# A change to a kernel

A Trainium2 kernel in Tile. Each change is traced through the code before it is run; then its result is given, and at the end why.

## The inputs

The reference program's inputs, by name, type and shape:

~~~text
L0_attn_x: float32 [8, 1024, 256]
L0_attn_Mq: float32 [256, 512]
L0_attn_Mk: float32 [256, 512]
L0_attn_Mv: float32 [256, 256]
L0_ffn_w_gate: float32 [704, 256]
L0_ffn_w_up: float32 [704, 256]
L0_ffn_w_down: float32 [256, 704]
L1_attn_w_qkv: float32 [256, 768]
L1_attn_b_qkv: float32 [768]
L1_attn_g_q: float32 [16]
L1_attn_be_q: float32 [16]
L1_attn_g_k: float32 [16]
L1_attn_be_k: float32 [16]
L1_attn_w_proj: float32 [256, 256]
L1_attn_b_proj: float32 [256]
L1_ffn_W: float32 [256, 256]
L1_ffn_b: float32 [256]
L1_ffn_R: float32 [8, 256]
L1_ffn_A: float32 [8, 16, 256]
L1_ffn_B: float32 [8, 256, 16]
~~~

## The kernel

This version passes the check below. Parts that the changes do not touch are left out, as marked.

~~~python
from contextlib import ExitStack, contextmanager
import concourse.bass as bass
import concourse.tile as tile
from concourse import mybir
from concourse.masks import make_identity
from concourse._compat import with_exitstack
F32 = mybir.dt.float32
I32 = mybir.dt.int32
AF = mybir.ActivationFunctionType
ALU = mybir.AluOpType
AX = mybir.AxisListType
PSUM = bass.MemoryType.PSUM
P = 128
PE, DVE, ACT, POOL, DMA, FREE = range(6)
AGAIN, DONE = "again", "done"
def work(*a):
    return tuple(zip(a[::2], a[1::2]))
# ... lines 18 to 20 left out
        self.free = [0.0] * 4
# ... lines 22 to 33 left out
    def next_bank(self):
        return self.banks[(self.turn + 1) % len(self.banks)]
    def read_bank(self, end):
        self.banks[self.taken.pop(0)] = end
    def run(self, ops, ready=0.0, free=None):
        free = self.free if free is None else free
        t, then = ready, 0.0
        for e, us in ops:
            if e == FREE:
                t, then = 0.0, ready
                continue
            if e != DMA:
                t = max(t, free[e])
            t += us
            if e != DMA:
                free[e] = t
            t = max(t + (self.late[e] if e < DMA else 0.0), then)
        return t
class Thread:
    def __init__(self, clock, gen, at=0.0):
        self.clock, self.gen = clock, gen
        self.over = False
        self.at = at
# ... lines 57 to 86 left out
        e, free = self.engine(), self.clock.free
# ... lines 88 to 96 left out
        self.at = max(self.at, c.run(self.item, max(self.at, c.now)))
# ... lines 98 to 100 left out
class Streams:
    def __init__(self, clock, gens, width):
        self.clock, self.todo, self.live, self.width = clock, list(gens), [], width
        self.at = 0.0
    def over(self):
        for t in self.live:
            if t.over:
                self.at = max(self.at, t.at)
        self.live = [t for t in self.live if not t.over]
        return not self.todo and not self.live
    def ready(self):
        while not self.over():
            while self.todo and len(self.live) < self.width:
                self.live.append(Thread(self.clock, self.todo.pop(0)))
            for t in self.live:
                yield from t.ready()
            if not any(t.over for t in self.live):
                return
# ... lines 119 to 123 left out
    def plan(self, first, last, keep=False, ahead=0):
        self.first, self.last, self.keep = first, last, keep
        self.begun = self.left
# ... lines 127 to 134 left out
def interleave(clock, main, sides, pace=0.0, least=1.5):
    sides = sorted(sides, key=lambda s: s.last)
    urgent = sorted(sides, key=lambda s: s.rank)
    step, left = -1, 0.0
    for spent, *slack, late in main:
        clock.tick += 1
        clock.aside = False
# ... lines 142 to 154 left out
        def fits(s, t, more):
# ... lines 156 to 160 left out
            free = list(clock.free)
            free[PE] = max(free[PE], clock.now)
            clock.run(t.item, t.at, free)
            now = max(free[PE], clock.now + more) + late * s.late(step)
# ... lines 165 to 168 left out
        for with_pe in (False, True, False):
            while True:
                more = 0.0
                if room > 0:
                    ready = sum(t.pe() for _, t in threads() if t.engine() == PE)
                    more = min(room, ready)
# ... lines 175 to 193 left out
def finish(clock, side, *others):
    while not side.thread.over:
        finish_one(clock, side, *others)
def finish_one(clock, side, *others):
    found = [(t.start(), side, t) for t in side.thread.ready()]
    found += [(t.start() + 2.0, s, t) for s in others for t in s.thread.ready()]
    clock.tick += 1
    if found:
        _, s, t = min(found, key=lambda f: f[0])
        clock.aside = True
        s.go(t)
        clock.idle = 0
    else:
        clock.free[PE] += 0.2
# ... lines 208 to 214 stand in the diff
    tc: tile.TileContext,
    x_in: bass.AP,
    mq: bass.AP,
    mk: bass.AP,
    mv: bass.AP,
    w_gate: bass.AP,
    w_up: bass.AP,
    w_down: bass.AP,
    w_qkv: bass.AP,
    b_qkv: bass.AP,
    g_q: bass.AP,
    be_q: bass.AP,
    g_k: bass.AP,
# ... lines 228 to 236 left out
):
    nc = tc.nc
    B, C, D = x_in.shape
    NT = C // P
    KD = D // P
    H0, K0 = 8, 64
    V0 = D // H0
    NPR = H0 // 2
    FF = w_gate.shape[0]
    BLK = 16
    FCH = [(i * P, min(P, FF - i * P)) for i in range((FF + P - 1) // P)]
    NF = len(FCH)
    HALF = FF // 2
    H1, HD = 16, 16
    NG, HG = 4, 4
    W = HG * HD
    E = ffn_rT.shape[1]
    ER = ffn_aT.shape[1]
# ... lines 255 to 267 stand in the diff
        spare[kind] += n
    @contextmanager
    def banks(pairs, singles):
        with tc.tile_pool(name="banks", bufs=1, space=PSUM, reuse_waits="tile") as pool:
            rings["u"] = [pool.tile([P, 2, 512], F32, name=f"pair{i}") for i in range(pairs)]
            rings["m"] = [pool.tile([P, 512], F32, name=f"bank{i}") for i in range(singles)]
            clock.set_banks(singles)
            yield
    def psum_m():
        return rings["m"][clock.take_bank()]
    def flat(t):
        return t.rearrange("p a b -> p (a b)")
# ... lines 280 to 300 stand in the diff
    ident = const.tile([P, P], F32, name="ident")
    make_identity(nc, ident)
    neg_half = const.tile([P, 2], F32, name="neg_half")
    nc.vector.memset(neg_half, -0.5)
    floor = const.tile([P, 1], F32, name="floor")
    nc.vector.memset(floor, 1e-12)
# ... lines 307 to 320 stand in the diff
        nc.gpsimd.tensor_scalar(
            y.bitcast(I32), v.bitcast(I32), -0.5, float(0x5F3759DF), ALU.mult, ALU.add
        )
        for _ in range(3):
            nc.gpsimd.tensor_tensor(t, y, y, ALU.mult)
            nc.gpsimd.tensor_tensor(t, t, v, ALU.mult)
            nc.gpsimd.tensor_scalar(t, t, -0.5, 1.5, ALU.mult, ALU.add)
            nc.gpsimd.tensor_tensor(y, y, t, ALU.mult)
        return y
    def normalised(dst, x, name):
        yield work(DVE, 1.06, POOL, 1.6)
        stats = work_pool.tile([P, 2, 6], F32, tag="ln_stats", name=f"st_{name}", bufs=4)
        mv = work_pool.tile([P, 2, 2], F32, tag="ln_mv", name=f"mv_{name}", bufs=4)
# ... lines 334 to 336 left out
        rstd = work_pool.tile([P, 2], F32, tag="ln_rstd", name=f"rs_{name}", bufs=4)
# ... lines 338 to 343 left out
        for i in range(2):
            nc.scalar.activation(
                dst[:, i, :], x[:, i, :], AF.Identity,
                bias=shift[:, i : i + 1], scale=rstd[:, i : i + 1],
            )
    def normalised_T(dst, x, name, row=None, held=False):
        if not held:
            yield from hold("w2")
        xn = w2([P, 2, D], f"xn_{name}")
        yield from normalised(xn, x, name)
        yield work(PE, 0.44, ACT, 0.5)
        pt = psum_m().rearrange("p (c t) -> p c t", c=KD)
        for i in range(2):
            for c in range(KD):
                nc.tensor.transpose(
                    pt[:, c, i * P : (i + 1) * P], xn[:, i, c * P : (c + 1) * P], ident
                )
        nc.scalar.copy(dst, pt)
        if not held:
            drop("w2")
        if row is not None:
# ... lines 365 to 373 stand in the diff
                yield from hold("w2", 2)
                yield work(DMA, 3.5)
                part = w2([P, 2, D], f"xp_{name}_{t0}")
                nc.sync.dma_start(
                    out=part,
                    in_=x[t0 * P : (t0 + 2) * P, :].rearrange("(n p) d -> p n d", p=P),
                )
            else:
                part = x[:, t0 : t0 + 2, :]
            held = len(x.shape) == 2
            yield from normalised_T(
                xnT[:, :, t0 * P : (t0 + 2) * P], part, f"{name}_{t0}", row, held
# ... lines 386 to 389 left out
            res["tiles"] += 2
        yield Streams(clock, [two(t0) for t0 in range(0, NT, 2)], width)
    def fp4(t, n, rows, name, exact=False):
# ... lines 393 to 397 left out
        def small(tag):
            return work_pool.tile([P, 64], F32, tag=f"q_{tag}", name=f"q_{tag}_{name}", bufs=4)
# ... lines 400 to 403 left out
        nc.vector.tensor_reduce(s_, blocks, AX.X, ALU.max, apply_absolute_value=True)
# ... lines 405 to 420 left out
        nc.vector.scalar_tensor_tensor(
            blocks, blocks, 1.0 - 2.0**-22, spread(rec), ALU.mult, ALU.mult
        )
        yield work(ACT, n / 1000)
        nc.scalar.activation(K, T, AF.Abs, scale=2.0**22)
        big = 1.5 * 2.0**22
        yield work(DVE, n / 850)
        nc.vector.scalar_tensor_tensor(T, K, big, T, ALU.max, ALU.add)
        yield work(POOL, n / 140)
        nc.gpsimd.tensor_scalar(K, K, big, None, ALU.max)
        nc.gpsimd.tensor_tensor(T, T, K, ALU.subtract)
        nc.gpsimd.tensor_tensor(blocks, blocks, spread(sc), ALU.mult)
        drop("q")
# ... lines 434 to 439 stand in the diff
            xnT = res["xnT"]
            if b == 0:
                yield from first_block()
            for t2 in range(0, NT, 2):
                while res["tiles"] < t2 + 2:
                    yield AGAIN
                yield work(PE, 1.71, ACT, 0.5)
                pv = psum_m()
                for i in range(2):
                    t = t2 + i
                    for c in range(KD):
                        nc.tensor.matmul(
                            pv[:, i * D : (i + 1) * D],
                            xnT[:, c, t * P : (t + 1) * P],
                            mv_sb[:, c, :],
                            start=(c == 0),
                            stop=(c == KD - 1),
                        )
                nc.scalar.copy(v[:, t2 : t2 + 2, :].rearrange("p t d -> p (t d)"), pv)
            while b == 1 and blocks[0] < NT - 1:
                yield AGAIN
            if b > 0:
                yield from first_block()
        def first_block():
            yield from hold("w2", 3)
            for i in (1, 0):
# ... lines 466 to 472 stand in the diff
        w = mk_sb if which else mq_sb
        pp = psum_m()
        ppv = pp.rearrange("p (r t) -> p r t", r=NPR)
        for pr in range(NPR):
            for c in range(KD):
                nc.tensor.matmul(
                    ppv[:, pr, :],
                    w[:, c, pr * P : (pr + 1) * P],
                    xnT[:, c, blk * P : (blk + 1) * P],
                    start=(c == 0),
                    stop=(c == KD - 1),
                )
        dst = w2([P, NPR, P], f"qk0_{b}_{blk}_{which}")
        res[blk, which] = dst
        if which == 0:
            nc.scalar.activation(dst, ppv, AF.Copy, scale=1.0 / float(K0) ** 0.5)
        else:
            nc.scalar.copy(dst, ppv)
            other = w2([P, NPR, P], f"qk0_{b}_{blk}_2")
# ... lines 492 to 496 left out
    def attention0(b, res, sides, halves=False, begin=None):
# ... lines 498 to 502 left out
        pairs, done_at = [0.0, 0.0], {}
        def scores(n):
            blk, j = divmod(n, H0)
            q = res[blk, 0]
            s = rings["u"][n % 2]
            for hi in range(2):
                r = slice(hi * K0, (hi + 1) * K0)
                k = res[blk, 1 if j % 2 == hi else 2]
                nc.tensor.matmul(
                    s[:, hi, :],
                    k[r, j // 2, :],
                    q[r, :, :],
                    start=True,
                    stop=True,
                )
            clock.free[PE] = max(clock.now, pairs[n % 2])
            t = clock.run(work(PE, 0.96, DVE, 1.14, ACT, 1.2), clock.now)
            pairs[n % 2] = done_at[n, "ex"] = t
            nm = work_pool.tile([P, 1], F32, tag="nm0", name=f"nm0_{b}_{n}", bufs=4)
            nc.vector.tensor_reduce(nm, s, AX.XY, ALU.max, negate=True)
            ex = w_ex(f"ex0_{b}_{n}")
            z = work_pool.tile([P, 1], F32, tag="z0", name=f"z0_{b}_{n}", bufs=4)
            nc.scalar.activation(ex, s, AF.Exp, bias=nm, accum_out=z)
            exs[n], zs[n] = ex, z
# ... lines 527 to 534 left out
        def values(n):
            blk, j = divmod(n, H0)
            p, t = divmod(blk, 2)
            clock.run(work(PE, 0.5), done_at[n, "vz"])
            if n % (2 * H0) == 0:
                acc[p] = acc_bank.rearrange("p (t h n) -> p t h n", t=2, h=2)
            po, ex, vz = acc[p], exs.pop(n), vzs.pop(n)
            for h in range(H0):
                nc.tensor.matmul(
                    po[(h % 4) * V0 : (h % 4 + 1) * V0, t, h // 4, :],
                    vz[:, h, :],
                    ex[:, h % 2, (h // 2) * P : (h // 2 + 1) * P],
                    start=(j == 0 and h < 4),
                    stop=(j == H0 - 1),
                    skip_group_check=True,
                )
        def finish(p):
            oT = work_pool.tile([P, 512], F32, tag="oT", name=f"oT0_{b}_{p}", bufs=1)
            nc.scalar.copy(oT, acc[p].rearrange("p t h n -> p (t h n)"))
            there = clock.run(work(ACT, 0.5), clock.now + 0.25)
            def rest():
                pt = psum_m()
                clock.read_bank(clock.run(work(PE, 0.6, DVE, 0.6), there))
                for i in range(4):
                    nc.tensor.transpose(
                        pt[:, i * P : (i + 1) * P], oT[:, i * P : (i + 1) * P], ident
                    )
                two = x[:, 2 * p : 2 * p + 2, :].rearrange("p t d -> p (t d)")
                nc.vector.tensor_tensor(two, two, pt, ALU.add)
                ready[b] = 2 * p + 2
# ... lines 565 to 569 left out
        rest = None
# ... lines 571 to 573 left out
        for n in range(0, N, 2):
# ... lines 575 to 578 left out
            spent = 0.0
# ... lines 580 to 592 left out
            if halves:
                yield spent, *ROOM[0]
                spent = 0.0
            else:
                yield None, *ROOM[0]
            if carry:
                carry.pop(0)()
                spent += 0.5
            if rest is not None:
                rest()
                rest = None
                spent += 0.5
            if n >= 2:
                rest = before(n)
# ... lines 607 to 612 stand in the diff
    wuT = const.tile([P, KD, FF], F32, name="wuT")
    wdT = const.tile([P, NF, D], F32, name="wdT")
    def prepare_fp4_weights():
        def rows_of(src, dst, nm, i0, i1):
            n = i1 - i0
            r0, rows = FCH[i0]
            yield from hold("w4")
            yield from hold("w3")
            yield work(DMA, 3.0)
            wq = w4([P, 2 * D], f"{nm}_{i0}")
            nc.sync.dma_start(
                out=wq[:rows, : n * D].rearrange("p (i d) -> p i d", d=D),
# ... lines 625 to 628 left out
            pt = psum_m().rearrange("p (c n) -> p c n", c=KD)
# ... lines 630 to 651 left out
        parts = [
# ... lines 653 to 660 left out
    def transpose_ff(dst, src):
        for f0, f1 in ((0, 4), (4, 6)):
            go = work(PE, 0.11 * (f1 - f0), ACT, 0.1 * (f1 - f0) + 0.1)
            yield go if f0 == 0 else work(FREE, 0) + go
            pt = psum_m()
# ... lines 666 to 674 left out
        res = {}
        begun = {"tiles": 0}
        ahead = 3
        done["tiles"] = 0
        def quantised(t2):
            while begun["tiles"] < t2 - ahead or ready.get(b, 0) < t2 + 2:
# ... lines 681 to 711 left out
            while t2 not in res or begun["tiles"] < t or not weights_done.get("fp4"):
# ... lines 713 to 719 left out
                    begun["tiles"] += 1
# ... lines 721 to 746 left out
            done["tiles"] += 1
        tiles = beside([one(t) for t in range(NT)], 3 if b == 0 else 4)
        pairs = beside([quantised(t2) for t2 in range(0, NT, 2)], 2)
# ... lines 750 to 769 left out
        for i, (g, be) in enumerate(((g_q, be_q), (g_k, be_k))):
# ... lines 771 to 776 left out
    def center(t, n, name):
        rows = t.rearrange("p (h d) -> p h d", d=HD)
# ... lines 779 to 784 left out
    def prepare_layer1():
# ... lines 786 to 794 left out
        yield work(DVE, 1.4)
        center(bqk_sb.rearrange("p s n -> p (s n)"), 2 * H1, "b")
        yield from hold("w4", 2)
        yield work(DVE, 0.5, PE, 0.9, DVE, 0.35)
        pb = psum_m()
        for c in range(KD):
            rows = w4([P, P], f"bv_{c}")
            nc.vector.tensor_scalar(
                rows, ident, 0.0, bv_sb[:, c : c + 1], ALU.mult, ALU.add
            )
            nc.tensor.matmul(
                pb[:, :D], rows, wproj_sb[:, c, :], start=(c == 0), stop=(c == KD - 1)
# ... lines 807 to 846 stand in the diff
            for t2 in range(p * TP, (p + 1) * TP, 2):
                while res["tiles"] < t2 + 2:
                    yield AGAIN
                yield work(FREE, 0, PE, 1.28, DVE, 0.34, ACT, 0.2)
                pq = psum_m()
                pqv = pq[:, : 6 * W].rearrange("p (t s w) -> p t s w", t=2, s=3)
                for i in range(2):
                    t = t2 + i
                    for c in range(KD):
                        nc.tensor.matmul(
                            pqv[:, i],
                            xnT[:, c, t * P : (t + 1) * P],
                            wqkv_sb[:, c, :].rearrange("p (s n) -> p s n", s=3)[:, :, cols],
                            start=(c == 0),
                            stop=(c == KD - 1),
                        )
                nc.vector.tensor_tensor(
                    qk[:, t2 : t2 + 2],
                    pqv[:, :, 0:2, :],
                    bqk_sb[:, :, cols].unsqueeze(1).to_broadcast([P, 2, 2, W]),
# ... lines 867 to 938 stand in the diff
                )
# ... lines 940 to 966 stand in the diff
            ex = w_ex(f"ex1_{G}_{s}")
            for k in range(2):
                h = 2 * i + k
                r = slice(h * 32, (h + 1) * 32)
                su = psum_m()
# ... lines 972 to 978 stand in the diff
                nc.scalar.activation(ex[:, k, :], su, AF.Exp)
                exs[h] = ex[:, k, :]
        def values(G, half, t, exs, first=0, end=512):
            va = v_aug[G % 3]
            clock.run(work(PE, 0.13 + (end - first) / 600), there[half * 16 + 2 * t + 1])
            for h in range(HG):
                nc.tensor.matmul(
                    acc_bank[h * 32 : h * 32 + 20, first:end],
                    va[:, t, h, :],
                    exs[h][:, first:end],
                    start=(t == 0 and first == 0),
                    stop=(t == NT - 1),
# ... lines 991 to 1023 stand in the diff
            first = maxima(0)
            for i in range(16):
                spent = 0.0
                next(first)
                next(first)
                clock.free[PE] = max(clock.now, *(clock.banks[k] for k in clock.taken))
                t = clock.run(work(PE, 1.07), clock.now) - 0.2
                for k in range(4):
                    clock.read_bank(clock.run(work(DVE, 0.6), t))
# ... lines 1033 to 1041 stand in the diff
            G = b * NG + g
            more = G + 1 < B * NG
            while more and G + 1 not in group:
                finish_one(clock, *sides)
            nxt = maxima(G + 1) if more else iter(())
            for i in range(16):
                spent = 0.0
                half_step(G, 2 * i)
# ... lines 1050 to 1121 stand in the diff
    def four_tiles(b, t4):
        x = xs[b]
        nm = f"{b}_{t4}"
        T4 = 4
        while projected_tiles[b]["tiles"] < t4 + 2:
            yield AGAIN
        yield from hold("w2", 5)
        gh = w2([P, T4, E, RK], f"gh_{nm}")
        G = work_pool.tile([P, T4, E], F32, tag="gate", name=f"gate_{nm}")
        apart = b == B - 1
        xnTs = {}
        def two(i2):
            t2 = t4 + i2
            while projected_tiles[b]["tiles"] < t2 + 2:
                yield AGAIN
            xnT = w2([P, KD, 2 * P], f"f1T_{b}_{t2}")
            part = x[:, t2 : t2 + 2, :]
# ... lines 1139 to 1159 left out
        def add(i2, factors):
            po = psum_m()
            for i in range(2):
                for n, (a, w, c) in enumerate(factors):
                    nc.tensor.matmul(
                        po[:, i * D : (i + 1) * D],
                        a[:, i2 + i, :] if c is None else a[:, c, i * P : (i + 1) * P],
                        w if c is None else w[:, c, :],
                        start=(n == 0),
                        stop=(n == len(factors) - 1),
                    )
            part = x[:, t4 + i2 : t4 + i2 + 2, :].rearrange("p t d -> p (t d)")
            nc.vector.tensor_tensor(part, part, po, ALU.add)
        yield Streams(clock, [two(0), two(2)], 2)
        drop("w2", 4 if apart else 2)
        def col(tag):
            return work_pool.tile([P, T4], F32, tag=f"g_{tag}", name=f"g_{tag}_{nm}")
# ... lines 1177 to 1196 left out
        k1, k2, rest = table("k1"), table("k2"), table("rest")
# ... lines 1198 to 1210 left out
        rows = gh.rearrange("p t e r -> p (t e) r")
# ... lines 1212 to 1220 left out
        pt = psum_m()
# ... lines 1222 to 1241 left out
    def side(gen, parts, first, last):
        return Side(clock, gen, sum(parts), first, last)
    C_LN, C_FF0, C_PREP, C_PROJ, C_FFN1, C_PRE0, C_WEIGHTS, C_LAYER1 = COSTS
    pre = [dict() for _ in range(B)]
    nrm = [dict() for _ in range(B)]
    os_ = {}
    def main_of(b):
        n, x, done = nrm[b], xs[b], {}
# ... lines 1250 to 1252 left out
        parts = [side(f, [C_FF0], 0, 0), side(ln, [C_LN], 0, 0), side(g, [C_PREP], 0, 0)]
# ... lines 1254 to 1259 left out
    with banks(2, 3):
        weights = side(prepare_fp4_weights(), [C_WEIGHTS], 0, 44)
        first = side(before_attention0(0, pre[0]), [C_PRE0], 0, 0)
# ... lines 1263 to 1268 left out
        xs[1] = load_x(1)
        main = main_of(0)
        sides = [
# ... lines 1272 to 1276 left out
        interleave(clock, attention0(0, pre[0], sides, halves=True, begin=begin), sides, 0.425)
        xs[2] = load_x(2)
        ahead = main_of(1)
        sides = [*plan(main, 0, 40, 46, 52), *plan(ahead, 40, 150, keep=True)]
        interleave(clock, attention0(1, pre[1], sides, halves=True), sides, 0.425)
        main = ahead
    for b in range(B):
        last = b == B - 1
        if 0 < b < B - 1:
            if b + 1 not in xs:
                xs[b + 1] = load_x(b + 1)
            main = main_of(b + 1)
            with banks(2, 3):
                sides = [
                    side(project1(b - 1, os_[b - 1]), [C_PROJ], 0, 12),
# ... lines 1292 to 1305 stand in the diff
            group1 = prepare_group(b + 1, 1, nrm[b + 1])
            sides += [*plan(main, 0, o + 32, o + 40, o + 46), side(group1, [C_PREP], o + 48, o + 60)]
        if b > 0:
            sides.append(side(feedforward1(b - 1), [C_FFN1], 0, 62))
        if b + 2 < B:
            sides.append(side(before_attention0(b + 2, pre[b + 2]), [C_PRE0], o + 36, o + 62))
        if last:
            end = beside([project1(b, os_[b]), feedforward1(b)], 2)
            end = side(end, [C_PROJ, C_FFN1], 57, 68).plan(57, 68, keep=True)
            sides.append(end)
        with banks(0, 7):
            interleave(clock, attention1(b, os_[b], sides), sides)
# ... lines 1318 to 1325 left out
):
# ... lines 1327 to 1343 left out
    for name, a in ins.items():
        a = np.ascontiguousarray(a)
        arrays[f"in_{name}_dram"] = a
        args.append(
            nc.dram_tensor(
# ... lines 1349 to 1351 left out
    shape = np.asarray(L0_attn_x).shape
    args.append(nc.dram_tensor("out_0_dram", shape, F32, kind="ExternalOutput").ap())
# ... lines 1354 to 1358 left out
~~~

## The check

Each version is built for the chip and then run in the instruction-level simulator with its race detector on. The run must end, and the outputs must be finite and agree with the reference within bounds. A version can fail by a data race, a semaphore race, a deadlock, NaN or inf, wrong values, a read of memory that it has not written, or a refusal by the build. The simulator fills memory that was never written with NaN and refuses most reads of bytes that still belong to an earlier tile. Tile gives a tile its slot at its first write; tiles of one tag take their slots in the order in which the code first writes them, while other ready work may be reordered; a deadlock over slots is found when the kernel is built.

## Change 1, to the kernel above

~~~diff
--- before.py
+++ after.py
@@ -208,7 +208,7 @@
         clock.idle += 1
         assert clock.idle < 4000
 ROOM = ((3, 4, 1), (3, 4, 1), (1, 1, 1), (2, 2, 1), (2, 3, 1))
-COSTS = (1.8, 66.3, 7.0, 8.6, 16.6, 12.0, 4.9, 0.5)
+COSTS = (1.8, 66.3, 5.1, 6.8, 16.6, 12.0, 4.9, 0.5)
 @with_exitstack
 def transformer_kernel(
     ctx: ExitStack,
@@ -255,13 +255,19 @@
     RK = ER // E
     const = ctx.enter_context(tc.tile_pool(name="const", bufs=1))
     work_pool = ctx.enter_context(tc.tile_pool(name="work", bufs=2))
+    dram = ctx.enter_context(tc.tile_pool(name="dram", bufs=2, space=bass.MemoryType.DRAM))
     psum = ctx.enter_context(tc.tile_pool(name="psum", bufs=1, space=PSUM))
     acc_bank = psum.tile([P, 512], F32, name="acc")
     rings = {}
     clock = Clock()
-    spare = {"w2": 9, "w3": 6, "w4": 6, "q": 4}
+    spare = {"w2": 8, "w3": 6, "w4": 6, "w8": 4, "q": 4, "by_i": 2}
+    moves = []
     def hold(kind, n=1):
         while spare[kind] < n:
+            if kind == "by_i" and moves and moves[0] <= clock.now:
+                moves.pop(0)
+                spare[kind] += 1
+                continue
             yield AGAIN
         spare[kind] -= n
     def drop(kind, n=1):
@@ -280,21 +286,23 @@
     def w_ex(name):
         return work_pool.tile([P, 2, 512], F32, tag="ex", name=name, bufs=4)
     def w2(shape, name):
-        return work_pool.tile(shape, F32, tag="w2", name=name, bufs=9)
+        return work_pool.tile(shape, F32, tag="w2", name=name, bufs=8)
     def w3(shape, name):
         return work_pool.tile(shape, F32, tag="w3", name=name, bufs=6)
     def w4(shape, name):
         return work_pool.tile(shape, F32, tag="w4", name=name, bufs=6)
     def w8(shape, name):
         return work_pool.tile(shape, F32, tag="w8", name=name, bufs=4)
-    def load_x(b):
+    def load_x(b, *cuts):
         x = work_pool.tile([P, NT, D], F32, tag="x", name=f"x_{b}", bufs=3)
         xv = x_in[b].rearrange("(n p) d -> p n d", p=P)
-        for h in range(2):
-            s = slice(h * NT // 2, (h + 1) * NT // 2)
-            nc.sync.dma_start(out=x[:, s, :], in_=xv[:, s, :])
+        t0 = 0
+        for t1, then in (*cuts, (NT, None)):
+            nc.sync.dma_start(out=x[:, t0:t1, :], in_=xv[:, t0:t1, :])
+            t0 = t1
+            if then is not None:
+                then()
         return x
-    xs = {0: load_x(0)}
     carry = []
     blocks = {}
     ready = {}
@@ -307,14 +315,17 @@
     order = const.tile([P, E], F32, name="order")
     for e in range(E):
         nc.vector.memset(order[:, e : e + 1], float(E - e))
-    def load_kxn(src, name):
-        k, n = src.shape
-        t = const.tile([P, k // P, n], F32, name=name)
-        nc.sync.dma_start(out=t, in_=src.rearrange("(c p) n -> p c n", p=P))
-        return t
-    mv_sb = load_kxn(mv, "mv_sb")
-    mq_sb = load_kxn(mq, "mq_sb")
-    mk_sb = load_kxn(mk, "mk_sb")
+    mk_sb, mq_sb, mv_sb = (const.tile([P, KD, n], F32, name=f"m{i}_sb") for i, n in enumerate((mk.shape[1], mq.shape[1], mv.shape[1])))
+    def load_m(*pairs):
+        for t, src in pairs:
+            nc.sync.dma_start(out=t, in_=src.rearrange("(c p) n -> p c n", p=P))
+    xs = {
+        0: load_x(
+            0,
+            (2, lambda: load_m((mk_sb, mk), (mq_sb, mq))),
+            (5, lambda: load_m((mv_sb, mv))),
+        )
+    }
     def rsqrt(v, n, name):
         y = work_pool.tile([P, n], F32, tag="var1_y", name=f"y_{name}", bufs=2)
         t = work_pool.tile([P, n], F32, tag="var1_t", name=f"t_{name}", bufs=1)
@@ -365,9 +376,14 @@
             clock.run(work(POOL, 1.3))
             nc.gpsimd.tensor_tensor(x, x, row.unsqueeze(1).to_broadcast([P, 2, D]), ALU.add)
     def layernorm_T(x, name, res, row=None, done=None, width=2):
+        while done is not None and done.get("tiles", 0) < 2:
+            yield AGAIN
+        yield from hold("w8", 2 if done is None else 1)
         xnT = w8([P, KD, C], f"xnT_{name}")
         res["xnT"], res["tiles"] = xnT, 0
         def two(t0):
+            while t0 > 0 and res.get("block") is False:
+                yield AGAIN
             while done is not None and done.get("tiles", 0) < t0 + 2:
                 yield AGAIN
             if len(x.shape) == 2:
@@ -434,6 +450,8 @@
     def before_attention0(b, res):
         v = w8([P, NT, D], f"v0_{b}")
         res["v"] = v
+        if b == 0:
+            res["block"] = False
         def rest():
             while res.get("tiles", 0) < 2:
                 yield AGAIN
@@ -466,7 +484,11 @@
                 yield work(FREE, 0, PE, 1.71, ACT, 0.5)
                 project0(b, res, 0, i)
             res["block"] = True
+        def begun():
+            while b > 1 and b - 2 not in begun1:
+                yield AGAIN
         norm = layernorm_T(xs.get(b, x_in[b]), f"a0_{b}", res, width={0: 4, 1: 1}.get(b, 2))
+        yield Streams(clock, [begun()], 1)
         yield Streams(clock, [norm, rest()], 2)
     def project0(b, res, blk, which):
         xnT = res["xnT"]
@@ -607,6 +629,7 @@
             yield spent, *ROOM[1]
         def last():
             weights(N - 1)
+            drop("w8", 2)
             carry.insert(0, before(N))
         carry.append(last)
     wgT = const.tile([P, KD, FF], F32, name="wgT")
@@ -807,40 +830,36 @@
             )
         nc.vector.tensor_tensor(bproj_sb, bproj_sb, pb[:, :D], ALU.add)
         drop("w4", 2)
-    q_aug = [const.tile([P, NT, HG, 32], F32, name=f"q_aug{i}") for i in range(2)]
-    k_aug = const.tile([P, NT, HG, 32], F32, name="k_aug")
+    qk_aug = const.tile([P, HG, NT, 32], F32, name="qk_aug")
     v_aug = [const.tile([P, NT, HG, 20], F32, name=f"v_aug{i}") for i in range(3)]
+    v_nat = const.tile([P, NT, HG, 20], F32, name="v_nat")
+    mx_aug = [const.tile([P, 2, 32], F32, name=f"mx_aug{i}") for i in range(2)]
     def init_pads():
-        for t in q_aug:
+        for t in mx_aug:
             nc.gpsimd.memset(t, 0.0)
-        for t in (k_aug, *v_aug):
+        for t in (qk_aug, v_nat, *v_aug):
             nc.gpsimd.memset(t, 0.0)
             nc.gpsimd.memset(t[:, :, :, HD : HD + 1], 1.0)
+    Q = P // 32
+    def quarters(t):
+        return t.rearrange("p (j t i) -> p j t i", j=Q, t=NT)
+    begun1 = set()
     heads_done = {}
+    heads_at = {}
     aug = {"busy": False}
-    group_done = {"values": 0, "queries": 0}
+    group_done = {"values": 0}
     group = {}
-    def heads_T(dst, src, t4):
-        pt = psum_m()
-        for i in range(4):
-            nc.tensor.transpose(
-                pt[:, i * P : (i + 1) * P],
-                src[:, t4 + i].rearrange("p h d -> p (h d)"),
-                ident,
-            )
-        nc.scalar.copy(dst[:, t4 * P : (t4 + 4) * P], pt)
     def prepare_group(b, g, res):
         G = b * NG + g
         nm = f"{b}_{g}"
-        while "xnT" not in res or group_done["values"] < G - 2 or group_done["queries"] < G - 1:
+        while "xnT" not in res or group_done["values"] < G - 2:
             yield AGAIN
         xnT = res["xnT"]
-        va, qa = v_aug[G % 3], q_aug[G % 2]
+        va = v_aug[G % 3]
         cols = slice(g * W, (g + 1) * W)
         parts = 2 if G == 0 else 1
         yield from hold("w4", 2 * parts)
         qk = w4([P, NT, 2, W], f"qk1_{nm}")
-        nc.gpsimd.memset(qa[:, :, :, HD : HD + 1], 0.0)
         TP = NT // parts
         for p in range(parts):
             ts = slice(p * TP, (p + 1) * TP)
@@ -867,72 +886,125 @@
                     ALU.add,
                 )
                 nc.scalar.copy(
-                    va[:, t2 : t2 + 2, :, :HD],
+                    v_nat[:, t2 : t2 + 2, :, :HD],
                     pqv[:, :, 2, :].rearrange("p t (h d) -> p t h d", h=HG),
+                )
+            mem = dram.tile([32, Q, TP // 4, 4, HG, 20], F32, tag="v_mem", name=f"v_mem_{nm}_{p}")
+            for j in range(Q):
+                nc.sync.dma_start(
+                    out=mem[:, j].rearrange("i q t h d -> i (q t h d)"),
+                    in_=v_nat[j * 32 : (j + 1) * 32, ts].rearrange("i t h d -> i (t h d)"),
+                )
+            for t in range(4):
+                out_t = va[t * 32 : (t + 1) * 32].rearrange("i (j q) h d -> i j q (h d)", q=2)
+                nc.sync.dma_start(
+                    out=out_t[:, :, p * TP // 4 : (p + 1) * TP // 4],
+                    in_=mem[:, :, :, t].rearrange("i j q h d -> i j q (h d)"),
                 )
             nr = TP * 2 * HG
             rows = qk[:, ts].rearrange("p t s (h d) -> p (t s h) d", h=HG)
             var = work_pool.tile([P, nr], F32, tag="var1", name=f"var1_{nm}_{p}")
             sq = w4([P, nr, HD], f"sq1_{nm}_{p}")
-            yield work(ACT, 0.15 + nr / 75)
-            nc.scalar.activation(sq, rows, AF.Square)
-            yield work(DVE, 0.1 + nr / 60, POOL, 3.6)
-            nc.vector.tensor_reduce(var, sq, AX.X, ALU.add)
+            halves = [slice(i * nr // 2, (i + 1) * nr // 2) for i in range(2)]
+            for h in halves:
+                yield work(ACT, 0.15 + nr / 150)
+                nc.scalar.activation(sq[:, h], rows[:, h], AF.Square)
+            for h in halves:
+                yield work(DVE, 0.1 + nr / 120)
+                nc.vector.tensor_reduce(var[:, h], sq[:, h], AX.X, ALU.add)
+            yield work(POOL, 3.6)
             nc.gpsimd.tensor_scalar(var, var, 1.0 / HD, 1e-5, ALU.mult, ALU.add)
             rstd = rsqrt(var, nr, f"{nm}_{p}")
-            yield work(DVE, 0.1 + nr / 60)
-            nc.vector.scalar_tensor_tensor(
-                rows, rows, 1.0, rstd.unsqueeze(2).to_broadcast([P, nr, HD]), ALU.mult, ALU.mult
-            )
+            for h in halves:
+                yield work(DVE, 0.1 + nr / 120)
+                nc.vector.scalar_tensor_tensor(
+                    rows[:, h], rows[:, h], 1.0,
+                    rstd[:, h].unsqueeze(2).to_broadcast([P, nr // 2, HD]),
+                    ALU.mult, ALU.mult,
+                )
             if p == 0:
                 kT = w4([P, C], f"kT1_{nm}")
                 qT = w4([P, C], f"qT1_{nm}")
-            for s, dst in ((1, k_aug), (0, qa)):
+            while p == 0 and aug["busy"]:
+                yield AGAIN
+            aug["busy"] = True
+            for s, dT in ((1, kT), (0, qT)):
                 part = qk[:, ts, s, :].rearrange("p t (h d) -> p t h d", h=HG)
                 gain, bias = (
                     gb_sb[:, i, s, :].unsqueeze(1).unsqueeze(1).to_broadcast([P, TP, HG, HD])
                     for i in range(2)
                 )
-                while s == 1 and p == 0 and aug["busy"]:
-                    yield AGAIN
-                aug["busy"] = True
                 yield work(POOL, 2.5 / parts)
                 nc.gpsimd.tensor_tensor(part, part, gain, ALU.mult)
-                nc.gpsimd.tensor_tensor(dst[:, ts, :, :HD], part, bias, ALU.add)
-            for dst, dT in ((k_aug, kT), (qa, qT)):
-                for t4 in range(p * TP, (p + 1) * TP, 4):
-                    go = work(PE, 0.44, ACT, 0.5)
-                    first = dst is k_aug and t4 == p * TP
-                    yield go if first else work(FREE, 0) + go
-                    heads_T(dT, dst, t4)
-                if dst is k_aug and p == parts - 1:
-                    aug["busy"] = False
+                nc.gpsimd.tensor_tensor(
+                    qk_aug[:, :, ts, :HD].rearrange("p h t d -> p t h d"), part, bias, ALU.add
+                )
+                mem = dram.tile([P, HG, TP * 32], F32, tag="qk_mem", name=f"qk_mem_{nm}_{s}_{p}", bufs=4)
+                for t0 in range(p * TP, (p + 1) * TP, 4):
+                    yield from hold("by_i")
+                    yield work(DVE, 0.6)
+                    ts4 = slice(t0, t0 + 4)
+                    by_i = work_pool.tile(
+                        [P, HG, 4 * 32], F32, tag="by_i", name=f"by_i_{nm}_{s}_{t0}"
+                    )
+                    nc.vector.transpose(
+                        by_i, qk_aug[:, :, ts4].rearrange("p h t d -> p h (t d)")
+                    )
+                    at = t0 % TP * 32
+                    nc.sync.dma_start(out=mem[:, :, at : at + P], in_=by_i)
+                    moves.append(clock.run(work(DMA, 2.5), clock.free[DVE]))
+                yield work(DMA, 2.5)
+                for h in range(HG):
+                    nc.sync.dma_start(
+                        out=quarters(dT)[h * 32 : (h + 1) * 32, :, ts].rearrange("d j t i -> d j (t i)"),
+                        in_=mem[:, h].rearrange("(j d) n -> d j n", j=Q),
+                    )
+            if p == parts - 1:
+                aug["busy"] = False
         drop("w4", 2 * parts - 2)
+        res["groups"] = res.get("groups", 0) + 1
+        if res["groups"] == NG:
+            drop("w8")
         yield DONE
         group[G] = (kT, qT)
     def maxima(G):
         kT, qT = group[G]
-        qa = q_aug[G % 2]
-        mx = work_pool.tile([P, 2, NT, HG], F32, tag="mx1", name=f"mx1_{G}")
-        def put(t0):
+        mx = work_pool.tile([P, 2, 2, HG, Q], F32, tag="mx1", name=f"mx1_{G}")
+        def put(q2):
+            m = mx_aug[G % 2][:, q2]
+            mT = work_pool.tile([P, 32], F32, tag="mxT", name=f"mxT_{G}_{q2}")
+            n = HG * Q
             nc.vector.scalar_tensor_tensor(
-                qa[:, t0 : t0 + 4, :, HD : HD + 1].rearrange("p t h o -> p t (h o)"),
-                mx[:, 0, t0 : t0 + 4],
+                m[:, :n],
+                mx[:, 0, q2].rearrange("p h j -> p (h j)"),
                 1.0,
-                mx[:, 1, t0 : t0 + 4],
+                mx[:, 1, q2].rearrange("p h j -> p (h j)"),
                 ALU.mult,
                 ALU.min,
             )
+            nc.vector.transpose(mT, m)
+            mem = dram.tile([HG, Q, 4, 32], F32, tag="mx_mem", name=f"mx_mem_{G}_{q2}")
+            for t in range(4):
+                nc.sync.dma_start(
+                    out=mem[:, :, t].rearrange("h j i -> (h j) i"), in_=mT[t * 32 : t * 32 + n]
+                )
+            for h in range(HG):
+                r = h * 32 + HD
+                nc.sync.dma_start(
+                    out=quarters(qT)[r : r + 1, :, q2 * 4 : q2 * 4 + 4],
+                    in_=mem[h : h + 1],
+                )
         for s in range(32):
             t, half, hp = s // 4, s // 2 % 2, s % 2
+            q2, j = divmod(t, Q)
             pms = []
             for i in range(2):
                 h = 2 * hp + i
-                r = slice(h * 32, (h + 1) * 32)
+                r = slice(h * 32, h * 32 + HD)
                 pm = psum_m()
                 nc.tensor.matmul(
                     pm,
-                    qT[r, t * P : (t + 1) * P],
+                    quarters(qT)[r, j, q2 * 4 : q2 * 4 + 4, :],
                     kT[r, half * 512 : (half + 1) * 512],
                     start=True,
                     stop=True,
@@ -940,27 +1012,27 @@
                 pms.append((h, pm))
             for h, pm in pms:
                 nc.vector.tensor_reduce(
-                    mx[:, half, t, h : h + 1], pm, AX.X, ALU.max, negate=True
+                    mx[:, half, q2, h, j : j + 1], pm, AX.X, ALU.max, negate=True
                 )
             if s % 16 == 15:
-                put(s // 16 * 4)
+                put(s // 16)
             yield
     def attention1(b, o, sides):
         exs, there = {}, {}
         def half_step(G, s):
             scores(G, s)
-            m = next(nxt, 0) is None
+            if next(nxt, 0) is not None:
+                s += 1
+                scores(G, s)
             n = len(clock.taken)
             clock.free[PE] = max(clock.now, *(clock.banks[k] for k in clock.taken))
             t = clock.run(work(PE, 1.07), clock.now) - 0.2
             for k in range(n):
-                end = clock.run(work(ACT, 0.5) if k < 2 else work(DVE, 0.6), t)
+                if k < 2 or s % 2 and G == B * NG - 1:
+                    there[s] = end = clock.run(work(ACT, 0.5), t)
+                else:
+                    end = clock.run(work(DVE, 0.6), t)
                 clock.read_bank(end)
-                if k == 1:
-                    there[s] = end
-        def other(pe, *ops):
-            clock.read_bank(clock.run(work(PE, pe + 0.2, *ops), clock.next_bank()))
-            return pe
         def scores(G, s):
             kT, qT = group[G]
             half, t, i = s // 16, s // 2 % 8, 1 - s % 2
@@ -972,7 +1044,7 @@
                 nc.tensor.matmul(
                     su,
                     kT[r, t * P : (t + 1) * P],
-                    qT[r, half * 512 : (half + 1) * 512],
+                    quarters(qT)[r, :, half * 4 : half * 4 + 4, :].rearrange("p j t i -> p t j i"),
                     start=True,
                     stop=True,
                 )
@@ -991,33 +1063,47 @@
                     skip_group_check=True,
                 )
             if t < NT - 1 or end < 512:
-                return None
+                return
             group_done["values"] += half
-            oT = work_pool.tile([P, 512], F32, tag="oT", name=f"oT1_{G}_{half}", bufs=1)
-            nc.vector.tensor_copy(oT, acc_bank)
+            give(G, half)
+        pending = []
+        def give(G, half):
+            g = G % NG
+            ot = work_pool.tile([P, 16, 32], F32, tag="oT", name=f"ot1_{G}_{half}", bufs=1)
+            nc.vector.transpose(flat(ot), acc_bank)
             clock.run(work(DVE, 0.6), clock.now)
-            return G, half, oT
-        def give(G, half, oT):
-            g = G % NG
-            pt = psum_m()
-            for i in range(4):
-                nc.tensor.transpose(
-                    pt[:, i * P : (i + 1) * P], oT[:, i * P : (i + 1) * P], ident
-                )
-            ptv = pt.rearrange("p (t h d) -> p t h d", t=4, h=HG)
-            rs = work_pool.tile([P, 4, HG, 1], F32, tag="rs1", name=f"rs1_{G}_{half}")
-            nc.vector.reciprocal(rs, ptv[:, :, :, HD : HD + 1])
-            nc.vector.tensor_tensor(
-                o[:, half * 4 : half * 4 + 4, g * W : (g + 1) * W].rearrange(
-                    "p t (h d) -> p t h d", h=HG
-                ),
-                ptv[:, :, :, :HD],
-                rs.to_broadcast([P, 4, HG, HD]),
-                ALU.mult,
-            )
-            if g == NG - 1:
-                heads_done[b] = half * 4 + 4
-        behind, out_of = None, None
+            def divide():
+                rs = work_pool.tile([P, 16, 1], F32, tag="rs1", name=f"rs1_{G}_{half}")
+                nc.vector.reciprocal(rs, ot[:, :, HD : HD + 1])
+                nc.vector.scalar_tensor_tensor(
+                    ot[:, :, :HD], ot[:, :, :HD], 1.0, rs.to_broadcast([P, 16, HD]),
+                    ALU.mult, ALU.mult,
+                )
+                clock.run(work(DVE, 0.5))
+            def lay_out():
+                od = work_pool.tile([P, 512], F32, tag="od", name=f"od1_{G}_{half}", bufs=1)
+                nc.vector.transpose(od, flat(ot))
+                there = clock.run(work(DVE, 0.6, DMA, 3.0))
+                if b not in begun1:
+                    while not spare["w8"]:
+                        finish_one(clock, *sides)
+                    spare["w8"] -= 1
+                    begun1.add(b)
+                r0 = g * W % P
+                for h in range(HG):
+                    nc.sync.dma_start(
+                        out=o[
+                            r0 + h * HD : r0 + (h + 1) * HD,
+                            g * W // P,
+                            half * 512 : half * 512 + 512,
+                        ],
+                        in_=od[h * 32 : h * 32 + HD],
+                    )
+                if g == NG - 1:
+                    heads_done[b] = half * 4 + 4
+                    heads_at[b] = there
+            pending.extend((divide, lay_out))
+        behind = None
         if b == 0:
             while 0 not in group:
                 finish_one(clock, *sides)
@@ -1033,9 +1119,6 @@
                 if carry:
                     carry.pop(0)()
                     spent += 0.7
-                if i == 10:
-                    heads_T(group[0][1], q_aug[0], 0)
-                    spent += other(0.5, ACT, 0.5)
                 yield spent, *ROOM[4]
             next(first, None)
         for g in range(NG):
@@ -1050,72 +1133,51 @@
                 if carry:
                     carry.pop(0)()
                     spent += 0.7
-                if out_of is not None:
-                    give(*out_of)
-                    spent += other(0.5, DVE, 0.6)
-                    out_of = None
-                if i == 9 and more:
-                    heads_T(group[G + 1][1], q_aug[(G + 1) % 2], 0)
-                    spent += other(0.5, ACT, 0.5)
-                if i == 2:
-                    heads_T(group[G][1], q_aug[G % 2], 4)
-                    group_done["queries"] = G + 1
-                    spent += other(0.5, ACT, 0.5)
+                if pending:
+                    pending.pop(0)()
                 yield spent, *ROOM[2]
                 idle = more and not clock.aside and spent == 0.0
                 part = 256 if idle and behind is not None else 0
                 if part:
                     values(*behind, 0, part)
-                half_step(G, 2 * i + 1)
-                yield None, *ROOM[3]
+                if more:
+                    half_step(G, 2 * i + 1)
+                    if pending:
+                        pending.pop(0)()
+                    yield None, *ROOM[3]
                 if behind is not None:
-                    out_of = values(*behind, part)
+                    values(*behind, part)
                 behind = (G, i // 8, i % 8, dict(exs))
             next(nxt, None)
             drop("w4", 2)
         def last():
-            out_of = values(*behind)
-            def rest():
-                give(*out_of)
-                other(0.5, DVE, 0.6)
-            carry.insert(0, rest)
+            values(*behind)
+            carry[:0] = pending
         carry.append(last)
     projected_tiles = [{"tiles": 0} for _ in range(B)]
     def project1(b, o):
         x = xs[b]
         done = projected_tiles[b]
         def projected(t2):
-            while heads_done.get(b, 0) < t2 + 2:
+            while heads_done.get(b, 0) < t2 + 2 or clock.now < heads_at[b]:
                 yield AGAIN
-            yield from hold("w2")
-            yield work(PE, 0.44, ACT, 0.5)
-            pt = psum_m()
-            for i in range(2):
-                for c in range(KD):
-                    nc.tensor.transpose(
-                        pt[:, (i * KD + c) * P : (i * KD + c + 1) * P],
-                        o[:, t2 + i, c * P : (c + 1) * P],
-                        ident,
-                    )
-            oT = w2([P, 2, KD, P], f"oTTs_{b}_{t2}")
-            nc.scalar.copy(oT.rearrange("p t c n -> p (t c n)"), pt)
             yield work(PE, 1.71, DVE, 0.6)
             po = psum_m()
             for i in range(2):
                 for c in range(KD):
                     nc.tensor.matmul(
                         po[:, i * D : (i + 1) * D],
-                        oT[:, i, c, :],
+                        o[:, c, (t2 + i) * P : (t2 + i + 1) * P],
                         wproj_sb[:, c, :],
                         start=(c == 0),
                         stop=(c == KD - 1),
                     )
             two = x[:, t2 : t2 + 2, :].rearrange("p t d -> p (t d)")
             nc.vector.tensor_tensor(two, two, po, ALU.add)
-            drop("w2")
             yield DONE
             done["tiles"] += 2
         yield Streams(clock, [projected(t2) for t2 in range(0, NT, 2)], 2)
+        drop("w8")
     def feedforward1(b):
         width = 2 if b == B - 1 else 1
         yield Streams(clock, [four_tiles(b, t4) for t4 in range(0, NT, 4)], width)
@@ -1292,14 +1354,14 @@
                     *plan(main, 8, 84, keep=True),
                 ]
                 interleave(clock, attention0(b + 1, pre[b + 1], sides), sides, 0.85)
-        os_[b] = w8([P, NT, D], f"o1_{b}")
+        os_[b] = w8([P, KD, C], f"o1_{b}")
         o = 16 if b == 0 else 0
         sides = [
-            side(prepare_group(b, 2, nrm[b]), [C_PREP], o, o + 12),
-            side(prepare_group(b, 3, nrm[b]), [C_PREP], o + 17, o + 28),
+            side(prepare_group(b, 2, nrm[b]), [C_PREP], o, o + 10),
+            side(prepare_group(b, 3, nrm[b]), [C_PREP], o + 16, o + 26),
         ]
         if b == 0:
-            sides.append(side(prepare_group(0, 1, nrm[0]), [C_PREP], 0, 14))
+            sides.insert(0, side(prepare_group(0, 1, nrm[0]), [C_PREP], 0, 12))
         if last:
             sides.append(side(project1(b - 1, os_[b - 1]), [C_PROJ], 0, 16))
         else:
~~~

### Trace

1. Hunks in order.
 - COSTS: two pacing numbers.
 - `dram` pool added; `spare` gets w2 8, w8 4, by_i 2; `moves` added; tag w2 goes to 8 slots.
 - `load_x` takes cuts; mk_sb, mq_sb, mv_sb load between x chunks.
 - `layernorm_T` holds w8; `two` waits on `block`; `before_attention0` gets `begun`; attention0's `last` drops w8.
 - q_aug and k_aug become one qk_aug; v_nat and mx_aug added.
 - `prepare_group`: v through DRAM; q and k through DVE transpose and DRAM (tags by_i, qk_mem, v_mem).
 - `maxima`: contraction over 16 rows, row HD delivered by DMA (mxT, mx_mem).
 - attention1: doubled half steps, `pending`, output by two DVE transposes (oT, od).
 - project1 reads o directly; os_ is `[P, KD, C]`; side plans moved.

2. Start loads. `for t1, then in (*cuts, (NT, None))` gives tiles 0:2, 2:5, 5:8, so all eight are written. mk and mq load after the first cut, mv after the second. All three const tiles are declared above `xs`, so the lambdas find them.

3. `block`. For b = 0, `res["block"] = False`; two(2), two(4), two(6) wait. two(0) does not, and `rest` needs only tiles >= 2 before `first_block`, which sets True. No cycle.

4. Layout of kT and qT. The DVE transpose works on 32x32 blocks. Input `qk_aug[:, :, ts4]` is partition j*32+i, free h, (t d). Output by_i is partition j*32+d, free h, (t i). Trip t0=0, TP=8: at=0, columns 0:128; t0=4: at=128. In group 0 with TP=4, p=1: t0=4, at=0, inside a TP*32=128 wide mem. The load takes `"(j d) n -> d j n"` on the DRAM side and writes partitions h*32+d through dim 0, so the skill's SBUF rule that partitions come from dim 0 alone is kept. Result: column j*256+t*32+i holds token t*128+j*32+i.

5. Does V follow the same permutation? Key block t in `kT[r, t * P : (t + 1) * P]` has j=t//2 and inner tokens (t%2)*4+t''. Its partition is t''*32+i. mem takes v_nat[j*32+i, q*4+t'']; out_t puts it at va[t''*32+i, j*2+q]. For t=5: j=2, q=1, token tiles 4 to 7, rows 64 to 95. Both agree. With parts=2, q=p and the slices are 0:1 and 1:2. Pads (ones at 16) come with v_nat, set in `init_pads`. The call itself is not printed, but its name existed already.

6. Queries. `"p j t i -> p t j i"` over half*4:half*4+4 gives natural token order in 512 columns. Good for o.

7. Maxima. For s=0, t=0: q2=0, j=0; s=15: t=3, j=3, put(0); s=31: t=7, put(1). lhsT columns are t''*32+i, so mx[t''*32+i, half, q2, h, j]. The two key halves are j 0,1 and j 2,3; together all keys. MIN of negated maxima is the negated maximum. mT row t''*32+(h j), column i; rows t*32:t*32+16 go to `mem[:, :, t]`; then row h*32+16 of qT, shape [1, 4, 4, 32] on both sides. Row 16 of qT first holds 1.0 from qk_aug, but maxima reads only `h * 32 + HD` rows, so that does not enter. mx_aug columns 16 to 31 are memset to zero, so the transpose reads written bytes.

8. Is row 16 in place before scores? put(1) comes at the 32nd step, before the next group's scores in code order, and Tile orders the DMA write, the DRAM read-back and the matmul read by tile. Within group G=0, 16 trips of two `next` give all 32 steps.

9. One v_nat for several groups: can group G+1 write it between G's copies and G's DMAs? Both traces yield between t2 steps. The gate is `group_done["values"] < G - 2`. For G=3 it needs values 1, which is raised by `values(*behind, part)` in trip i=0 of group 1, after `while more and G + 1 not in group` has ended for group 2. So group 2 is complete; the same holds for later G inside one batch. Group 2 against group 1 has no such gate (values 0 suffices): the plans are steps 0 to 12 and 16 to 26. finish_one at step 16 may advance group 2, but then group 1 would have to be still in its first four projection steps. `sides.insert(0, ...)` makes group 1 the primary. The body of interleave that applies `first` is left out; the printed plan separates them. A small residue remains.

10. qk_aug: `while p == 0 and aug["busy"]` then True until the last part. There is no yield between test and set, so it is exclusive. Within a group, the q write after the k transposes is a WAR on a tile, ordered by Tile.

11. w4. kT is now first written before qk is last read (s=0 still reads qk). Hold is 2 for parts=1. Live: qk, sq; sq dies at the reduce; kT joins qk; after s=0's multiply-add qk dies; qT joins kT. Never above 2. For parts=2: qk, kT, qT, sq_1 is 4, held 4. Closed by the count.

12. by_i: 2 slots, each handed back when `moves[0] <= clock.now`; nothing else holds them, and by data the DMA that frees them depends only on the transpose before it.

13. w8, 4 slots. Before attention0(0): a0_0 takes 2. a0_1 takes 2, total 4. nrm0 takes 1 after attention0(0)'s `last` drops 2. Could nrm0 take its one before a0_1? Then a0_1 would wait for a drop that sits in carry. nrm0 needs feed-forward tiles >= 2; a0_1 needs only x_1. The side list of that phase is left out, so the order rests there. Next: nrm0, os0, then a0_2 only after `begun1` has 0, and nrm1 after nrm0's drop at four groups: at most 4. Later: nrm1, a0_2 (2), os0; project1 drops os0. Last batch: os2, nrm3, os3. lay_out's `while not spare["w8"]` has drops to come.

14. w2 at 8. feedforward1 holds 5, first_block 3: full, and feedforward1 then drops; project1 no longer takes any. With b=1, first_block waits for `blocks[0]` at NT-1. No ring found.

15. half_step in the last group: `iter(())` returns 0, so both scores run, s turns odd and `there[s]` is set with the odd key that `values` reads. ex: two live in behind, two new, 4 slots. The second half_step is skipped by `if more`. psum_m gives 4 of 7 banks.

16. Output. acc_bank rows h*32+20 to h*32+31 are not written by attention1, but attention0 wrote all four 32-row groups of the same tile. ot[h*32+i, c, d]; divide touches :16; second transpose gives od[h*32+d, query]. Only rows h*32:h*32+16 go out. g=3: r0=64, chunk 1. project1 uses features on partitions against wproj chunk c. Matches. VectorE may read PSUM; the transposes have one input.

17. oT has one slot: half 1's ot comes 8 trips after half 0's, whose lay_out popped within two. At the end `carry[:0] = pending` runs before attention0's finish. `heads_at` is set with `heads_done`, read only after it.

18. Space: out go 12 KiB of q_aug and k_aug and one w2 slot; in come 4, 2.5, 0.5, 4, 2 and small ones. No growth to sum.

19. Weighing: no certain fault is found. The riskiest new access is the shared v_nat, closed for G >= 3 by the `group_done["values"]` gate and for G = 2 by the side plan. Next is w8's order in the first attention, whose lines are left out. Whether the builder takes the multi-dimensional transpose operands is not stated by the Trainium skill. The forecast is that this version passes.

Verdict before the run: it passes the check (chance of passing: 80 in 100).

### Result

The version passed the check.

## Why change 1 passed

A near version deadlocked:

~~~text
DeadlockException: Deadlock detected!
Tile o1_0_4339 (needed by I-5232, InstDMACopy from kernel.py::1036) is waiting for a slot of tag 'w8' of pool 'work' (bufs=4); all of that tag's slots are held by v0_2_4342, xnT_a0_2_4678, xnT_a1_0_170, xnT_a1_1_2197.
Tile od1_0_1_5457 (needed by I-5458, InstStreamTranspose from kernel.py::1033) is waiting for a slot of tag 'od' of pool 'work' (bufs=1); all of that tag's slots are held by od1_0_0_5230.
If the tiles on a line above must be live at the same time, raise bufs= for their tag or give some of them another tag.
  line 1346, in kernel: with tile.TileContext(nc) as tc:
~~~

From that version to this one (the hunks that bear on the fault; 6 others are left out):

~~~diff
--- before.py
+++ after.py
@@ -256,11 +256,17 @@
     const = ctx.enter_context(tc.tile_pool(name="const", bufs=1))
     work_pool = ctx.enter_context(tc.tile_pool(name="work", bufs=2))
+    dram = ctx.enter_context(tc.tile_pool(name="dram", bufs=2, space=bass.MemoryType.DRAM))
     psum = ctx.enter_context(tc.tile_pool(name="psum", bufs=1, space=PSUM))
     acc_bank = psum.tile([P, 512], F32, name="acc")
     rings = {}
     clock = Clock()
-    spare = {"w2": 8, "w3": 6, "w4": 6, "q": 4}
+    spare = {"w2": 8, "w3": 6, "w4": 6, "w8": 4, "q": 4, "by_i": 2}
+    moves = []
     def hold(kind, n=1):
         while spare[kind] < n:
+            if kind == "by_i" and moves and moves[0] <= clock.now:
+                moves.pop(0)
+                spare[kind] += 1
+                continue
             yield AGAIN
         spare[kind] -= n
@@ -371,4 +377,7 @@
             nc.gpsimd.tensor_tensor(x, x, row.unsqueeze(1).to_broadcast([P, 2, D]), ALU.add)
     def layernorm_T(x, name, res, row=None, done=None, width=2):
+        while done is not None and done.get("tiles", 0) < 2:
+            yield AGAIN
+        yield from hold("w8", 2 if done is None else 1)
         xnT = w8([P, KD, C], f"xnT_{name}")
         res["xnT"], res["tiles"] = xnT, 0
@@ -476,5 +485,9 @@
                 project0(b, res, 0, i)
             res["block"] = True
+        def begun():
+            while b > 1 and b - 2 not in begun1:
+                yield AGAIN
         norm = layernorm_T(xs.get(b, x_in[b]), f"a0_{b}", res, width={0: 4, 1: 1}.get(b, 2))
+        yield Streams(clock, [begun()], 1)
         yield Streams(clock, [norm, rest()], 2)
     def project0(b, res, blk, which):
@@ -617,4 +630,5 @@
         def last():
             weights(N - 1)
+            drop("w8", 2)
             carry.insert(0, before(N))
         carry.append(last)
@@ -830,4 +844,5 @@
     def quarters(t):
         return t.rearrange("p (j t i) -> p j t i", j=Q, t=NT)
+    begun1 = set()
     heads_done = {}
     heads_at = {}
@@ -912,17 +940,30 @@
                     qk_aug[:, :, ts, :HD].rearrange("p h t d -> p t h d"), part, bias, ALU.add
                 )
-                yield work(DVE, 1.15 / parts, DMA, 3.5)
-                by_i = work_pool.tile(
-                    [P, HG, TP * 32], F32, tag="by_i", name=f"by_i_{nm}_{p}_{s}", bufs=1
-                )
-                nc.vector.transpose(by_i, qk_aug[:, :, ts].rearrange("p h t d -> p h (t d)"))
-                for j in range(Q):
+                mem = dram.tile([P, HG, TP * 32], F32, tag="qk_mem", name=f"qk_mem_{nm}_{s}_{p}", bufs=4)
+                for t0 in range(p * TP, (p + 1) * TP, 4):
+                    yield from hold("by_i")
+                    yield work(DVE, 0.6)
+                    ts4 = slice(t0, t0 + 4)
+                    by_i = work_pool.tile(
+                        [P, HG, 4 * 32], F32, tag="by_i", name=f"by_i_{nm}_{s}_{t0}"
+                    )
+                    nc.vector.transpose(
+                        by_i, qk_aug[:, :, ts4].rearrange("p h t d -> p h (t d)")
+                    )
+                    at = t0 % TP * 32
+                    nc.sync.dma_start(out=mem[:, :, at : at + P], in_=by_i)
+                    moves.append(clock.run(work(DMA, 2.5), clock.free[DVE]))
+                yield work(DMA, 2.5)
+                for h in range(HG):
                     nc.sync.dma_start(
-                        out=quarters(dT)[:, j, ts].rearrange("(h d) t i -> d h (t i)", h=HG),
-                        in_=by_i[j * 32 : (j + 1) * 32],
+                        out=quarters(dT)[h * 32 : (h + 1) * 32, :, ts].rearrange("d j t i -> d j (t i)"),
+                        in_=mem[:, h].rearrange("(j d) n -> d j n", j=Q),
                     )
             if p == parts - 1:
                 aug["busy"] = False
         drop("w4", 2 * parts - 2)
+        res["groups"] = res.get("groups", 0) + 1
+        if res["groups"] == NG:
+            drop("w8")
         yield DONE
         group[G] = (kT, qT)
@@ -1021,25 +1067,41 @@
             group_done["values"] += half
             give(G, half)
+        pending = []
         def give(G, half):
             g = G % NG
             ot = work_pool.tile([P, 16, 32], F32, tag="oT", name=f"ot1_{G}_{half}", bufs=1)
             nc.vector.transpose(flat(ot), acc_bank)
-            rs = work_pool.tile([P, 16, 1], F32, tag="rs1", name=f"rs1_{G}_{half}")
-            nc.vector.reciprocal(rs, ot[:, :, HD : HD + 1])
-            nc.vector.scalar_tensor_tensor(
-                ot[:, :, :HD], ot[:, :, :HD], 1.0, rs.to_broadcast([P, 16, HD]), ALU.mult, ALU.mult
-            )
-            od = work_pool.tile([P, 512], F32, tag="od", name=f"od1_{G}_{half}", bufs=1)
-            nc.vector.transpose(od, flat(ot))
-            r0 = g * W % P
-            for h in range(HG):
-                nc.sync.dma_start(
-                    out=o[r0 + h * HD : r0 + (h + 1) * HD, g * W // P, half * 512 : half * 512 + 512],
-                    in_=od[h * 32 : h * 32 + HD],
-                )
-            there = clock.run(work(DVE, 1.7, DMA, 3.0), clock.now)
-            if g == NG - 1:
-                heads_done[b] = half * 4 + 4
-                heads_at[b] = there
+            clock.run(work(DVE, 0.6), clock.now)
+            def divide():
+                rs = work_pool.tile([P, 16, 1], F32, tag="rs1", name=f"rs1_{G}_{half}")
+                nc.vector.reciprocal(rs, ot[:, :, HD : HD + 1])
+                nc.vector.scalar_tensor_tensor(
+                    ot[:, :, :HD], ot[:, :, :HD], 1.0, rs.to_broadcast([P, 16, HD]),
+                    ALU.mult, ALU.mult,
+                )
+                clock.run(work(DVE, 0.5))
+            def lay_out():
+                od = work_pool.tile([P, 512], F32, tag="od", name=f"od1_{G}_{half}", bufs=1)
+                nc.vector.transpose(od, flat(ot))
+                there = clock.run(work(DVE, 0.6, DMA, 3.0))
+                if b not in begun1:
+                    while not spare["w8"]:
+                        finish_one(clock, *sides)
+                    spare["w8"] -= 1
+                    begun1.add(b)
+                r0 = g * W % P
+                for h in range(HG):
+                    nc.sync.dma_start(
+                        out=o[
+                            r0 + h * HD : r0 + (h + 1) * HD,
+                            g * W // P,
+                            half * 512 : half * 512 + 512,
+                        ],
+                        in_=od[h * 32 : h * 32 + HD],
+                    )
+                if g == NG - 1:
+                    heads_done[b] = half * 4 + 4
+                    heads_at[b] = there
+            pending.extend((divide, lay_out))
         behind = None
         if b == 0:
@@ -1109,4 +1178,5 @@
             done["tiles"] += 2
         yield Streams(clock, [projected(t2) for t2 in range(0, NT, 2)], 2)
+        drop("w8")
     def feedforward1(b):
         width = 2 if b == B - 1 else 1
~~~

The place that could most easily have broken is the four-slot tag `w8`. Rule, from the text of the check: a tile takes its slot at its first write, so a tile allocated early can still come last.

In the near version `o1_0`, first written by the DMA I-5232, found all four slots held by `v0_2`, `xnT_a0_2`, `xnT_a1_0` and `xnT_a1_1`. Batch 2's attention input had taken two slots before the first write to `o`. The DMA that reads `od1_0_0` could not run, so I-5458 waited for the single `od` slot. Why the four holders never came free is likely work queued behind these two; the message does not name it.

Here `while b > 1 and b - 2 not in begun1` keeps batch 2 from holding `w8` until batch 0 is in `begun1`. `lay_out` runs `while not spare["w8"]`, takes one and does `begun1.add(b)` before the first DMA into `o`. The counted `hold("w8", 2 if done is None else 1)` is balanced by `drop("w8", 2)` in attention0 and one drop after `NG` groups; the one that `lay_out` takes is balanced by the drop at the end of project1. If both layer-1 inputs of batches 0 and 1 are live, two slots remain; `o1_0` takes one, so batch 2's pair waits for a drop.

On a chip. No chip run of this version is shown, and a pass in the simulator leaves that open.

The trace in hindsight. Step 13 decided it: "a0_2 only after `begun1` has 0". False there: "nrm1 after nrm0's drop at four groups". No printed line orders that, and the near run's message holds `xnT_a1_0` and `xnT_a1_1` together. The total of 4 still stands through the counts.

Step 12, "depends only on the transpose before it", omits the earlier `nc.sync` DMAs on the same queue, behind which this DMA is issued.

Step 19 ranks `v_nat` above `w8`; the near run shows `w8` failing. The early order in step 13 and the G = 2 separation in step 9 rested on left-out lines; "Last batch: os2, nrm3, os3" guesses B, which is 8. The pass settles the early `w8` order and the transpose operands' acceptance.

To carry over. When a change makes a tile's first write later, list which tiles of its tag can be first written before it, and check that a gate or count reserves its slot.
